# A change to a kernel

A Trainium2 kernel in raw Bass. Each change is traced through the code before it is run; then its result is given, and at the end why.

## The inputs

From the reference program:

~~~python
kernel_name = 'mk_recurrent_d1_jaxref_r8_241f96'
_drawn_inputs = setup_inputs
def setup_inputs(seed: int=0):
    np.random.seed(seed)
    _w = jnp.asarray
    def _L0_attn_setup():
        import jax, jax.numpy as jnp
        import numpy as np
        H = 512
        D = H // 4
        key = jax.random.key(seed)
        k1, k2, k3, k4, k5 = jax.random.split(key, 5)
        x = jax.random.normal(k1, (4, 512, H), dtype=jnp.float32)
        s_in = 1.0 / np.sqrt(H)
        Wqkv = jax.random.normal(k2, (H, 3 * D), dtype=jnp.float32) * s_in
        bqkv = jax.random.normal(k3, (3 * D,), dtype=jnp.float32) * 0.01
        Wo = jax.random.normal(k4, (D, H), dtype=jnp.float32) * (1.0 / np.sqrt(D))
        bo = jax.random.normal(k5, (H,), dtype=jnp.float32) * 0.01
        return {'x': x, 'Wqkv': Wqkv, 'bqkv': bqkv, 'Wo': Wo, 'bo': bo}
    _L0_attn_in = _L0_attn_setup()
    def _L0_ffn_setup():
        import jax, jax.numpy as jnp
        import numpy as np
        H = 512
        I = 1792
        G = 128
        def dequant(q, s, g=G):
            O, In = q.shape
            return (q.reshape(O, In // g, g).astype(s.dtype) * s[:, :, None]).reshape(O, In)
        key = jax.random.key(seed)
        ks = jax.random.split(key, 7)
        x = jax.random.normal(ks[0], (2, 256, H), dtype=jnp.float32)
        def mk_qlinear(kq, ksc, out_d, in_d):
            q = jax.random.randint(kq, (out_d, in_d), -8, 8, dtype=jnp.int32)
            s = jax.random.uniform(ksc, (out_d, in_d // G), dtype=jnp.float32, minval=0.005, maxval=0.02)
            return (q, s)
        gate_q, gate_s = mk_qlinear(ks[1], ks[2], I, H)
        up_q, up_s = mk_qlinear(ks[3], ks[4], I, H)
        down_q, down_s = mk_qlinear(ks[5], ks[6], H, I)
        return {'x': x, 'gate_q': gate_q, 'gate_s': gate_s, 'up_q': up_q, 'up_s': up_s, 'down_q': down_q, 'down_s': down_s}
    _L0_ffn_in = _L0_ffn_setup()
    _d = {'L0_attn_x': _L0_attn_in['x'], 'L0_attn_Wqkv': _L0_attn_in['Wqkv'], 'L0_attn_bqkv': _L0_attn_in['bqkv'], 'L0_attn_Wo': _L0_attn_in['Wo'], 'L0_attn_bo': _L0_attn_in['bo'], 'L0_ffn_gate_q': _L0_ffn_in['gate_q'], 'L0_ffn_gate_s': _L0_ffn_in['gate_s'], 'L0_ffn_up_q': _L0_ffn_in['up_q'], 'L0_ffn_up_s': _L0_ffn_in['up_s'], 'L0_ffn_down_q': _L0_ffn_in['down_q'], 'L0_ffn_down_s': _L0_ffn_in['down_s']}
    _x0 = _d['L0_attn_x']
    _d['L0_attn_x'] = jax.random.normal(jax.random.fold_in(jax.random.key(seed), 1), (1, 2048, 512), dtype=_x0.dtype)
    del _x0
    return _d
def setup_inputs(seed=0):
    import zlib
    import numpy as np
    out = dict(_drawn_inputs(seed))
    spreads = {}
    factors = {'L0_attn_bo': 2.688}
    for name, (base, spread) in spreads.items():
        noise = np.random.default_rng([zlib.crc32(name.encode()), seed]).standard_normal(out[name].shape)
        drawn = base * np.exp(spread * noise) if base else spread * noise
        out[name] = jnp.asarray(drawn.astype(out[name].dtype))
    for name, factor in factors.items():
        out[name] = (out[name] * factor).astype(out[name].dtype)
    return out
~~~

## The kernel

This version passes the check below. Parts that the changes do not touch are left out, as marked.

~~~python
from contextlib import ExitStack
import concourse.bass as bass
from concourse import mybir
F32 = mybir.dt.float32
F16 = mybir.dt.float16
BF16 = mybir.dt.bfloat16
I32 = mybir.dt.int32
ALU = mybir.AluOpType
ACT = mybir.ActivationFunctionType
AX_X = mybir.AxisListType.X
AX_XY = mybir.AxisListType.XY
ABSMAX = bass.bass_isa.ReduceOp.absmax
P = 128
ROWS = 2048
HID = 512
D = HID // 4
INNER = 1792
LN_EPS = 1e-5
HT = HID // P
OT = INNER // P
RT = ROWS // P
CHUNK = 512
NC = ROWS // CHUNK
TPC = CHUNK // P
HALF = 1024
NH = ROWS // HALF
X_EXP = 11
X_SCALE = float(2 ** X_EXP)
PROB_EXP = 8
SHIFT_EXP = 22
# ... lines 31 to 33 left out
SCALE_BITS = float((127 + 14 + 127) << 23)
INVERSE_BITS = float((127 + 127) << 23)
FULL = [("g", 0), ("u", 0), ("y", 0), ("g", 1), ("u", 1), ("y", 1),
        ("g", 2), ("u", 2), ("y", 2), ("g", 3), ("u", 3), ("y", 3)]
OPEN = [x for x in FULL if x[0] != "y"]
ACT_DRAINS = [("g", 0), ("u", 0), ("y", 1), ("y", 2), ("y", 3)]
DVE_DRAINS = [x for x in FULL if x not in ACT_DRAINS]
RING = 4
STEPS = NH * OT
MAX_ITEMS = [2, 1, 1, 2, 1, 0, 1, 1, 1, 1, 1, 2, 1, 1, 0, 0]
SHIFT_AT = 13
INVERT_AT = 4
OUT_AT = 12
LAG = 3
def before(step, of, opening):
    if isinstance(step, int) and step <= 2:
        return opening * step
    return (step - 2) * of + 2 * opening
def slot_of(step, at):
    if isinstance(step, int) and step < 2:
        return (step * len(OPEN) + at + 2) % (RING - 1)
    return at % RING
def products_before(step):
    return before(step, len(FULL), len(OPEN))
def act_drains_before(step):
    return before(step, len(ACT_DRAINS), 2)
def dve_drains_before(step):
    return before(step, len(DVE_DRAINS), 6)
def build(nc, x, xT, wqkv, bqkv, wo, bo, gate_q, gate_s, up_q, up_s, down_q, down_s, outT):
    ctx = ExitStack()
    with ctx:
        def sb(name, shape, dt, scope=ctx):
            return scope.enter_context(nc.sbuf_tensor(name, shape, dt))
        def pb(name, shape, dt, scope=ctx):
            return scope.enter_context(nc.psum_tensor(name, shape, dt))
        def sem(name):
            return ctx.enter_context(nc.semaphore(name))
# ... lines 71 to 74 left out
        attnT = sb("attnT", [P, HT, ROWS], F32)
# ... lines 76 to 78 left out
        gate_dq = sb("gate_dq", [P, OT, HT], F32)
        up_dq = sb("up_dq", [P, OT, HT], F32)
# ... lines 81 to 100 left out
        ysum = sb("ysum", [P, HT, ROWS], F32)
# ... lines 102 to 144 left out
        g32 = sb("g32", [P, 2, HALF], F32, ffn)
        u32 = sb("u32", [P, 2, HALF], F32, ffn)
        silu32 = sb("silu32", [P, HALF], F32, ffn)
        h32 = sb("h32", [P, 2, HALF], F32, ffn)
        h16 = sb("h16", [P, 2, 2, HALF], F16, ffn)
        x_res = sb("x_res", [P, HT, HALF], F32, ffn)
# ... lines 151 to 162 left out
        ffn_ps = pb("ffn_ps", [P, RING, 2, CHUNK], F32)
        names = """weights_landed wo_landed scales_landed residual_landed int4_landed
# ... lines 165 to 169 left out
            exp32_done exp16_done p_lo_ready pv_product p_summed sum_hi_ready sum_split sum_spread
            sum_inverted o_copied o_scaled o32_ready o_hi_ready o_lo_ready attn_product attn_stored
            dve_small ysum_zeroed ffn_product act_drained dve_drained silu_done h_ready h_hi_ready
            h_lo_ready y_added final_silu final_scaled final_ready""".split()
        s = {n: sem(n) for n in names}
        x_landed = [sem(f"x_landed_{c}") for c in range(NC)]
        def first(n):
            return isinstance(n, int) and n == 0
        block = ctx.enter_context(nc.Block())
        @block.sync
        def _(sp):
            xv = x.rearrange("(t p) h -> p t h", p=P)
            for c in range(NC):
                if c == 1:
                    sp.wait_ge(s["weights_landed"], 16)
                    sp.wait_ge(s["wo_landed"], 16)
                if c:
                    sp.wait_ge(x_landed[c - 1], 16)
                sp.dma_start(x_rows[:, c * TPC:(c + 1) * TPC, :],
                             xv[:, c * TPC:(c + 1) * TPC, :]).then_inc(x_landed[c], 16)
            xTv = xT.rearrange("(j p) r -> p j r", p=P)
            outv = outT.rearrange("(j p) r -> p j r", p=P)
            sp.wait_ge(s["attn_stored"], NC * HT)
            for half in range(NH):
                rows = slice(half * HALF, (half + 1) * HALF)
                if half:
                    sp.wait_ge(s["out_stored"], 16 * half * HT)
                sp.dma_start(x_res[:], xTv[:, :, rows]).then_inc(s["residual_landed"], 16)
                for j in range(HT):
                    sp.wait_ge(s["final_ready"], half * HT + j + 1)
                    sp.dma_start(outv[:, j, rows], x_res[:, j, :]).then_inc(s["out_stored"], 16)
            sp.wait_ge(s["out_stored"], 16 * NH * HT)
        @block.gpsimd
        def _(pool):
            nc.gpsimd.memset(ident[:], 0.0).then_inc(s["identity_zeroed"], 1)
            nc.gpsimd.memset(ones16[:], 1.0)
            nc.gpsimd.memset(shift_up[:], float(2 ** SHIFT_EXP)).then_inc(s["consts_ready"], 1)
            pool.wait_ge(s["identity_zeroed"], 1)
            nc.gpsimd.affine_select(out=ident[:], in_=ident[:], compare_op=ALU.not_equal, fill=1.0,
                                    base=0, pattern=[[-1, P]], channel_multiplier=1
                                    ).then_inc(s["identity_ready"], 1)
            pool.wait_ge(s["absmax_ready"], 1)
            nc.gpsimd.partition_all_reduce(absmax_all[:], absmax[:], P, ABSMAX
                                           ).then_inc(s["absmax_spread"], 1)
            for t in range(1, RT):
                if t % TPC == 0 or t == 1:
                    pool.wait_ge(s["moments_ready"], t // TPC + 1)
                if t >= 2 * TPC:
                    pool.wait_ge(s["xn_transposed"], t - 2 * TPC + 1)
                nc.gpsimd.tensor_scalar(xn16[:, t % (2 * TPC), 0, :], x_rows[:, t, :],
                                        x_mul[:, t:t + 1], x_add[:, t:t + 1],
                                        ALU.mult, ALU.add).then_inc(s["xn_hi_ready"], 1)
                if t < 2 * TPC:
                    continue
                pool.wait_ge(s["xn_hi_ready"], t)
                nc.gpsimd.tensor_scalar(x_rows[:, t, :], x_rows[:, t, :],
                                        x_mul[:, t:t + 1], x_add[:, t:t + 1],
                                        ALU.mult, ALU.add).then_inc(s["xn32_ready"], 1)
            for dst, src in ((gate16, gate_q), (up16, up_q), (down16, down_q)):
                pool.dma_start(dst[:], src).then_inc(s["int4_landed"], 16)
            pool.wait_ge(s["xn_lo_ready"], RT)
            nc.gpsimd.memset(ysum[:], 0.0).then_inc(s["ysum_zeroed"], 1)
            def sum_probabilities(n):
                for k in range(1, RT):
                    pool.wait_ge(s["exp32_done"], n * RT + k + 1)
                    if k == 1:
                        if not first(n):
                            pool.wait_ge(s["sum_split"], n)
                        total = p32[:, 0, :]
                    else:
                        pool.wait_ge(s["p_summed"], n * (RT - 1) + k - 1)
                        total = p_sum[:]
                    nc.gpsimd.tensor_tensor(p_sum[:], total, p32[:, k % 4, :], ALU.add
                                            ).then_inc(s["p_summed"], 1)
            sum_probabilities(0)
            with pool.Fori(1, NC) as n:
                sum_probabilities(n)
            def add(t, j, rows, drained):
                pool.wait_ge(s["act_drained"], drained)
                if not (isinstance(t, int) and t == 2):
                    pool.wait_ge(s["y_added"], (t - 3) * 3 + j)
                nc.gpsimd.tensor_tensor(ysum[:, j, rows], ysum[:, j, rows], y_part[:, j - 1, :],
                                        ALU.add).then_inc(s["y_added"], 1)
            def ffn_step(t, parity, half):
                with_y = half is not None
                if with_y:
                    rows = slice(half * HALF, (half + 1) * HALF)
                    add(t, 1, rows, act_drains_before(t) + 3)
                pool.wait_ge(s["h_hi_ready"], t)
                nc.gpsimd.tensor_tensor(h16[:, parity, 1, :], h32[:, parity, :],
                                        h16[:, parity, 0, :], ALU.subtract).then_inc(s["h_lo_ready"], 1)
                if with_y:
                    add(t, 2, rows, act_drains_before(t) + 4)
                    add(t, 3, rows, act_drains_before(t) + 5)
            def final_add(half, j):
                rows = slice(half * HALF, (half + 1) * HALF)
                pool.wait_ge(s["final_scaled"], half * HT + j + 1)
                pool.wait_ge(s["residual_landed"], 16 * (half + 1))
                xr = x_res[:, j, :] if isinstance(j, int) else \
                    x_res[:, bass.ds(j, 1), :].rearrange("p a r -> p (a r)")
                ys = ysum[:, j, rows] if isinstance(j, int) else \
                    ysum[:, bass.ds(j, 1), rows].rearrange("p a r -> p (a r)")
                nc.gpsimd.tensor_tensor(xr, ys, xr, ALU.add).then_inc(s["final_ready"], 1)
            ffn_step(1, 0, None)
            ffn_step(2, 1, 0)
            ffn_step(3, 0, 0)
            with pool.Fori(2, OT // 2) as pair:
                ffn_step(pair * 2, 1, 0)
                ffn_step(pair * 2 + 1, 0, 0)
            ffn_step(OT, 1, 0)
            ffn_step(OT + 1, 0, 0)
            with pool.Fori(0, HT) as j:
                ffn_step(j * 2 + OT + 2, 1, 1)
                ffn_step(j * 2 + OT + 3, 0, 1)
                final_add(0, j)
            with pool.Fori(OT // 2 + 1 + HT, OT) as pair:
                ffn_step(pair * 2, 1, 1)
                ffn_step(pair * 2 + 1, 0, 1)
            rows = slice((NH - 1) * HALF, NH * HALF)
            add(STEPS, 2, rows, act_drains_before(STEPS) + 1)
            add(STEPS, 3, rows, act_drains_before(STEPS) + 2)
            final_add(NH - 1, 0)
            final_add(NH - 1, 1)
        @block.scalar
        def _(act):
            act.dma_start(wqkv32[:], wqkv.rearrange("(i p) f -> p i f", p=P)
# ... lines 296 to 323 left out
            def store_v(c):
# ... lines 325 to 327 left out
                nc.scalar.activation(v16[:, 0, bass.ds(c * TPC, TPC), :],
                                     qkv_ps[:, 2, :].rearrange("p (t d) -> p t d", d=D), ACT.Copy,
                                     scale=qkv_unscale[:, 0:1]).then_inc(s["qkv_hi_ready"], 1)
                nc.scalar.activation(qkv32[:, 2, :], qkv_ps[:, 2, :], ACT.Copy,
                                     scale=qkv_unscale[:, 0:1]).then_inc(s["qkv32_ready"], 1)
# ... lines 333 to 373 left out
            def copy_o(m):
                act.wait_ge(s["pv_product"], (m + 1) * RT)
                if not first(m):
                    act.wait_ge(s["o_scaled"], m)
                nc.scalar.activation(o_raw[:], o_ps[:], ACT.Copy).then_inc(s["o_copied"], 1)
            def add_v_bias(m):
                act.wait_ge(s["o_scaled"], m + 1)
                if not first(m):
                    act.wait_ge(s["o_lo_ready"], m)
                    act.wait_ge(s["attn_product"], m * HT)
                args = dict(bias=bqkv_sc[:, 2:3])
                nc.scalar.activation(o32[:], o_norm[:], ACT.Identity, **args).then_inc(s["o32_ready"], 1)
                nc.scalar.activation(o16[:, 0, :], o_norm[:], ACT.Identity, **args
                                     ).then_inc(s["o_hi_ready"], 1)
            def store_attention(m, j):
                act.wait_ge(s["attn_product"], m * HT + j + 1)
                nc.scalar.activation(attnT[:, j, bass.ds(m * CHUNK, CHUNK)], tail_ps[:], ACT.Identity,
                                     scale=attn_unscale[:, 0:1], bias=bo_col[:, j:j + 1]
                                     ).then_inc(s["attn_stored"], 1)
# ... lines 393 to 404 left out
            with act.Fori(1, NC) as n:
                attention(n, True)
            def drain(t, order, item, dst, scale):
                act.wait_ge(s["ffn_product"], products_before(t) + order.index(item) + 1)
                src = ffn_ps[:, slot_of(t, order.index(item)), :, :]
                nc.scalar.activation(dst.rearrange("p (a b) -> p a b", b=CHUNK), src, ACT.Copy,
                                     scale=scale).then_inc(s["act_drained"], 1)
            def start_sums(t, order, parity, tile):
                if not (isinstance(t, int) and t < 2):
                    act.wait_ge(s["h_ready"], t - 1)
                drain(t, order, ("g", 0), g32[:, parity, :], gate_dq[:, bass.ds(tile, 1), 0])
                drain(t, order, ("u", 0), u32[:, parity, :], up_dq[:, bass.ds(tile, 1), 0])
            def silu_of(t, parity):
                act.wait_ge(s["dve_drained"], dve_drains_before(t + 1) - 1)
                if not first(t):
                    act.wait_ge(s["h_ready"], t)
                nc.scalar.activation(silu32[:], g32[:, parity, :], ACT.Silu).then_inc(s["silu_done"], 1)
            def h_hi(t, parity):
                act.wait_ge(s["h_ready"], t + 1)
                if not (isinstance(t, int) and t < 2):
                    act.wait_ge(s["ffn_product"], products_before(t + 1))
                nc.scalar.activation(h16[:, parity, 0, :], h32[:, parity, :], ACT.Copy
                                     ).then_inc(s["h_hi_ready"], 1)
            def y_drain(t, order, tile, j):
                if not (isinstance(t, int) and t == 2):
                    act.wait_ge(s["y_added"], (t - 3) * 3 + j)
                drain(t, order, ("y", j), y_part[:, j - 1, :], down_dq[:, j, bass.ds(tile, 1)])
            def ffn_step(t, parity, tile, y_tile):
                start_sums(t, FULL, parity, tile)
                y_drain(t, FULL, y_tile, 1)
                h_hi(t - 1, 1 - parity)
                y_drain(t, FULL, y_tile, 2)
                silu_of(t, parity)
                y_drain(t, FULL, y_tile, 3)
            def final_silu(half, j):
                rows = slice(half * HALF, (half + 1) * HALF)
                nc.scalar.activation(ysum[:, bass.ds(j, 1), rows], ysum[:, bass.ds(j, 1), rows],
                                     ACT.Silu).then_inc(s["final_silu"], 1)
            copy_o(NC - 1)
            act.wait_ge(s["p_summed"], NC * (RT - 1))
            start_sums(0, OPEN, 0, 0)
            add_v_bias(NC - 1)
            silu_of(0, 0)
            start_sums(1, OPEN, 1, 1)
            for j in range(2):
                store_attention(NC - 1, j)
            h_hi(0, 0)
            for j in range(2, HT):
                store_attention(NC - 1, j)
            silu_of(1, 1)
            ffn_step(2, 0, 2, 0)
            ffn_step(3, 1, 3, 1)
# ... lines 457 to 459 left out
            ffn_step(OT, 0, 0, OT - 2)
            ffn_step(OT + 1, 1, 1, OT - 1)
            with act.Fori(0, HT) as j:
                act.wait_ge(s["y_added"], 3 * OT)
                act.wait_ge(s["dve_drained"], dve_drains_before(OT + 1) + 1)
                final_silu(0, j)
                ffn_step(j * 2 + OT + 2, 0, j * 2 + 2, j * 2)
                ffn_step(j * 2 + OT + 3, 1, j * 2 + 3, j * 2 + 1)
            with act.Fori(OT // 2 + 1 + HT, OT) as pair:
                ffn_step(pair * 2, 0, pair * 2 - OT, pair * 2 - OT - 2)
                ffn_step(pair * 2 + 1, 1, pair * 2 + 1 - OT, pair * 2 - OT - 1)
            h_hi(STEPS - 1, 1)
            for i, j in enumerate((2, 3)):
                act.wait_ge(s["y_added"], (STEPS - 3) * 3 + j)
                act.wait_ge(s["ffn_product"], products_before(STEPS) + i + 1)
                nc.scalar.activation(y_part[:, j - 1, :].rearrange("p (a b) -> p a b", b=CHUNK),
                                     ffn_ps[:, j, :, :], ACT.Copy, scale=down_dq[:, j, OT - 2:OT - 1]
                                     ).then_inc(s["act_drained"], 1)
            for j in range(HT):
                act.wait_ge(s["dve_drained"], dve_drains_before(STEPS) + 2 + j + 1)
                final_silu(NH - 1, j)
        @block.vector
        def _(dve):
            small = [0]
            def chain(op):
                small[0] += 1
                op.then_inc(s["dve_small"], 1)
                dve.wait_ge(s["dve_small"], small[0])
            def statistics(c):
                dve.wait_ge(x_landed[c], 16)
                for t in range(c * TPC, (c + 1) * TPC):
                    last = nc.vector.bn_stats(bn6[:, t, :], x_rows[:, t, :])
                last.then_inc(s["stats_ready"], 1)
# ... lines 493 to 543 left out
            def reduce_scores(n, item):
                dve.wait_ge(s["max_product"], n * RT + item + 1)
                nc.vector.reduce_max(max_parts[:, item % 4, item // 4:item // 4 + 1],
                                     max_ps[:, item % 2, :], AX_X).then_inc(s["max_reduced"], 1)
# ... lines 548 to 637 left out
            def p_lo(n, k):
                dve.wait_ge(s["exp16_done"], n * RT + k + 1)
                nc.vector.tensor_tensor(p16[:, k % 4, 1, :], p32[:, k % 4, :], p16[:, k % 4, 0, :],
                                        ALU.subtract).then_inc(s["p_lo_ready"], 1)
            def split_sum(m):
                dve.wait_ge(s["p_summed"], (m + 1) * (RT - 1))
                if not first(m):
                    dve.wait_ge(s["sum_spread"], m)
                nc.vector.tensor_copy(p_sum16[:, 0, :], p_sum[:]).then_inc(s["sum_hi_ready"], 1)
                dve.wait_ge(s["sum_hi_ready"], m + 1)
                nc.vector.tensor_tensor(p_sum16[:, 1, :], p_sum[:], p_sum16[:, 0, :], ALU.subtract
                                        ).then_inc(s["sum_split"], 1)
            def invert_sum(m, j):
                dve.wait_ge(s["sum_spread"], m + 1)
                part = slice(j * P, (j + 1) * P)
                nc.vector.reciprocal(inv_sum[:, part], tail_ps[:, part]).then_inc(s["sum_inverted"], 1)
            def scale_o(m):
                dve.wait_ge(s["o_copied"], m + 1)
                dve.wait_ge(s["sum_inverted"], (m + 1) * TPC)
                if not first(m):
                    dve.wait_ge(s["o_hi_ready"], m)
                nc.vector.tensor_tensor(o_norm[:], o_raw[:], inv_sum[:], ALU.mult
                                        ).then_inc(s["o_scaled"], 1)
            def split_o(m):
                dve.wait_ge(s["o_hi_ready"], m + 1)
                nc.vector.tensor_tensor(o16[:, 1, :], o32[:], o16[:, 0, :], ALU.subtract
                                        ).then_inc(s["o_lo_ready"], 1)
# ... lines 665 to 688 left out
            attention(NC - 1, True, False)
            def accumulate(t, order, item, dst, scale):
                dve.wait_ge(s["ffn_product"], products_before(t) + order.index(item) + 1)
                dst = dst.rearrange("p (a b) -> p a b", b=CHUNK)
                nc.vector.scalar_tensor_tensor(dst, ffn_ps[:, slot_of(t, order.index(item)), :, :], scale,
                                               dst, ALU.mult, ALU.add).then_inc(s["dve_drained"], 1)
            def make_h(t, parity):
                dve.wait_ge(s["silu_done"], t + 1)
                dve.wait_ge(s["dve_drained"], dve_drains_before(t + 1))
                if not (isinstance(t, int) and t < 2):
                    dve.wait_ge(s["h_lo_ready"], t - 1)
                nc.vector.tensor_tensor(h32[:, parity, :], silu32[:], u32[:, parity, :], ALU.mult
                                        ).then_inc(s["h_ready"], 1)
            def gate_up(t, order, parity, tile, g, done):
                if g == 1:
                    dve.wait_ge(s["act_drained"], act_drains_before(t) + 1)
                else:
                    dve.wait_ge(s["dve_drained"], done + 2 * g - 3)
                accumulate(t, order, ("g", g), g32[:, parity, :], gate_dq[:, bass.ds(tile, 1), g])
                if g == 1:
                    dve.wait_ge(s["act_drained"], act_drains_before(t) + 2)
                else:
                    dve.wait_ge(s["dve_drained"], done + 2 * g - 2)
                accumulate(t, order, ("u", g), u32[:, parity, :], up_dq[:, bass.ds(tile, 1), g])
            def ffn_step(t, parity, tile, y_tile, half):
                rows = slice(half * HALF, (half + 1) * HALF)
                if isinstance(t, int) and t == 2:
                    dve.wait_ge(s["ysum_zeroed"], 1)
                else:
                    dve.wait_ge(s["dve_drained"], dve_drains_before(t) - 6)
                accumulate(t, FULL, ("y", 0), ysum[:, 0, rows], down_dq[:, 0, bass.ds(y_tile, 1)])
                for g in range(1, HT):
                    gate_up(t, FULL, parity, tile, g, dve_drains_before(t) + 1)
                make_h(t, parity)
            def final_scale(half, j):
                rows = slice(half * HALF, (half + 1) * HALF)
                dve.wait_ge(s["final_silu"], half * HT + j + 1)
                ys = ysum[:, bass.ds(j, 1), rows]
                nc.vector.tensor_tensor(ys, ys, attnT[:, bass.ds(j, 1), rows], ALU.mult
                                        ).then_inc(s["final_scaled"], 1)
            split_sum(NC - 1)
            gate_up(0, OPEN, 0, 0, 1, 0)
            for j in range(TPC):
                invert_sum(NC - 1, j)
            scale_o(NC - 1)
            gate_up(0, OPEN, 0, 0, 2, 0)
            gate_up(0, OPEN, 0, 0, 3, 0)
            split_o(NC - 1)
            make_h(0, 0)
            for g in range(1, HT):
                gate_up(1, OPEN, 1, 1, g, dve_drains_before(1))
            make_h(1, 1)
            ffn_step(2, 0, 2, 0, 0)
            ffn_step(3, 1, 3, 1, 0)
            with dve.Fori(2, OT // 2) as pair:
                ffn_step(pair * 2, 0, pair * 2, pair * 2 - 2, 0)
                ffn_step(pair * 2 + 1, 1, pair * 2 + 1, pair * 2 - 1, 0)
            ffn_step(OT, 0, 0, OT - 2, 0)
            ffn_step(OT + 1, 1, 1, OT - 1, 0)
            with dve.Fori(0, HT) as j:
                ffn_step(j * 2 + OT + 2, 0, j * 2 + 2, j * 2, 1)
                final_scale(0, j)
                ffn_step(j * 2 + OT + 3, 1, j * 2 + 3, j * 2 + 1, 1)
            with dve.Fori(OT // 2 + 1 + HT, OT) as pair:
                ffn_step(pair * 2, 0, pair * 2 - OT, pair * 2 - OT - 2, 1)
                ffn_step(pair * 2 + 1, 1, pair * 2 + 1 - OT, pair * 2 - OT - 1, 1)
            rows = slice((NH - 1) * HALF, NH * HALF)
            def close(product, j, tile, sums):
                dve.wait_ge(s["ffn_product"], products_before(STEPS) + product + 1)
                dve.wait_ge(s[sums[0]], sums[1])
                dst = ysum[:, j, rows].rearrange("p (a b) -> p a b", b=CHUNK)
                nc.vector.scalar_tensor_tensor(dst, ffn_ps[:, j, :, :], down_dq[:, j, tile:tile + 1],
                                               dst, ALU.mult, ALU.add).then_inc(s["dve_drained"], 1)
            done = dve_drains_before(STEPS)
            close(2, 0, OT - 2, ("dve_drained", done - 6))
            close(3, 1, OT - 2, ("y_added", 3 * (STEPS - 3) + 1))
            dve.wait_ge(s["h_hi_ready"], STEPS)
            nc.vector.tensor_tensor(h16[:, 1, 1, :], h32[:, 1, :], h16[:, 1, 0, :], ALU.subtract
                                    ).then_inc(s["h_lo_ready"], 1)
            summed = 3 * (STEPS - 2)
            for j, sums in enumerate((("dve_drained", done + 1), ("dve_drained", done + 2),
                                      ("y_added", summed + 1), ("y_added", summed + 2))):
                close(4 + j, j, OT - 1, sums)
            for j in range(HT):
                final_scale(NH - 1, j)
            for j in (2, 3):
                dve.wait_ge(s["final_scaled"], (NH - 1) * HT + j + 1)
                dve.wait_ge(s["residual_landed"], 16 * NH)
                dve.wait_ge(s["final_ready"], (NH - 1) * HT + j)
                nc.vector.tensor_tensor(x_res[:, j, :], ysum[:, j, rows], x_res[:, j, :], ALU.add
                                        ).then_inc(s["final_ready"], 1)
        @block.tensor
        def _(pe):
            PAIRS = ((0, 0), (0, 1), (1, 0))
# ... lines 783 to 862 left out
            def weighted_values(n, k):
                if k == 0 and first(n):
                    pe.wait_ge(s["qkv_lo_ready"], 3 * NC)
                pe.wait_ge(s["p_lo_ready"], n * RT + k + 1)
                if k == 0 and not first(n):
                    pe.wait_ge(s["o_copied"], n)
                for i, (a, b) in enumerate(PAIRS):
                    last = nc.tensor.matmul(o_ps[:], v16[:, a, k, :], p16[:, k % 4, b, :],
                                            start=(k == 0 and i == 0), stop=(k == RT - 1 and i == 2))
                last.then_inc(s["pv_product"], 1)
            def spread_sum(m):
                pe.wait_ge(s["sum_split"], m + 1)
                if not first(m):
                    pe.wait_ge(s["attn_stored"], m * HT)
                for part in range(2):
                    last = nc.tensor.matmul(tail_ps[:], ones16[:], p_sum16[:, part, :],
                                            start=(part == 0), stop=(part == 1))
                last.then_inc(s["sum_spread"], 1)
            def attention_out(m, j):
                if j == 0:
                    pe.wait_ge(s["o_lo_ready"], m + 1)
                else:
                    pe.wait_ge(s["attn_stored"], m * HT + j)
                for i, (a, b) in enumerate(PAIRS):
                    last = nc.tensor.matmul(tail_ps[:], wo16[:, a, j * P:(j + 1) * P], o16[:, b, :],
                                            start=(i == 0), stop=(i == 2))
                last.then_inc(s["attn_product"], 1)
# ... lines 890 to 910 left out
            for k in range(RT - LAG, RT):
                weighted_values(NC - 1, k)
            def drained(t, order, at):
                item = order[at]
                if item in ACT_DRAINS:
                    own = [x for x in ACT_DRAINS if x in order].index(item)
                    pe.wait_ge(s["act_drained"], act_drains_before(t) + own + 1)
                else:
                    own = [x for x in order if x in DVE_DRAINS].index(item)
                    pe.wait_ge(s["dve_drained"], dve_drains_before(t) + own + 1)
            def gate_up_product(t, order, at, tile, rows):
                kind, g = order[at]
                w16 = gate16 if kind == "g" else up16
                for half in range(2):
                    r0 = rows + half * CHUNK
                    for part in range(2):
                        last = nc.tensor.matmul(ffn_ps[:, slot_of(t, at), half, :],
                                                w16[:, g, bass.ds(tile * P, P)],
                                                xnT[:, part, g, r0:r0 + CHUNK],
                                                start=(part == 0), stop=(part == 1))
                last.then_inc(s["ffn_product"], 1)
            def down_product(slot, j, tile, h_parity):
                for half in range(2):
                    for part in range(2):
                        last = nc.tensor.matmul(
                            ffn_ps[:, slot, half, :],
                            down16[:, bass.ds(tile, 1), j * P:(j + 1) * P].rearrange("p a b -> p (a b)"),
                            h16[:, h_parity, part, half * CHUNK:(half + 1) * CHUNK],
                            start=(part == 0), stop=(part == 1))
                last.then_inc(s["ffn_product"], 1)
            def opening_step(t, at):
                n = t * len(OPEN) + at - (RING - 1)
                if n >= 0:
                    drained(n // len(OPEN), OPEN, n % len(OPEN))
                gate_up_product(t, OPEN, at, t, 0)
            def ffn_step(t, parity, tile, y_tile, rows):
                for at in range(len(FULL)):
                    if at >= RING:
                        drained(t, FULL, at - RING)
                    elif isinstance(t, int) and t == 2:
                        if at < RING - 1:
                            drained(1, OPEN, len(OPEN) - (RING - 1) + at)
                        else:
                            pe.wait_ge(s["attn_stored"], NC * HT)
                    else:
                        drained(t - 1, FULL, len(FULL) + at - RING)
                    kind, j = FULL[at]
                    if kind != "y":
                        gate_up_product(t, FULL, at, tile, rows)
                        continue
                    if j == 0:
                        pe.wait_ge(s["h_lo_ready"], t - 1)
                    down_product(at % RING, j, y_tile, parity)
            pe.wait_ge(s["int4_landed"], 3 * 16)
# ... lines 965 to 969 left out
            spread_sum(NC - 1)
            for at in range(3, len(OPEN)):
                opening_step(0, at)
            opening_step(1, 0)
            opening_step(1, 1)
            for j in range(HT):
                attention_out(NC - 1, j)
                opening_step(1, 2 + j)
            opening_step(1, 6)
            opening_step(1, 7)
            ffn_step(2, 0, 2, 0, 0)
            ffn_step(3, 1, 3, 1, 0)
            with pe.Fori(2, OT // 2) as pair:
# ... lines 983 to 989 left out
            for j in (2, 3, 0, 1):
                if j == 2:
                    pe.wait_ge(s["h_lo_ready"], STEPS - 1)
                drained(STEPS - 1, FULL, len(FULL) + j - RING)
                down_product(j, j, OT - 2, 0)
            pe.wait_ge(s["h_lo_ready"], STEPS)
            for j in range(HT):
                if j < 2:
                    pe.wait_ge(s["dve_drained"], dve_drains_before(STEPS) + j + 1)
                else:
                    pe.wait_ge(s["act_drained"], act_drains_before(STEPS) + j - 1)
                down_product(j, j, OT - 1, 1)
def kernel(L0_attn_x, L0_attn_Wqkv, L0_attn_bqkv, L0_attn_Wo, L0_attn_bo, L0_ffn_gate_q,
# ... lines 1003 to 1006 left out
    def columns(a, width):
        a = np.asarray(a).reshape(-1, P, width)
        return a.transpose(1, 0, 2)
    def grouped(q):
        q = np.asarray(q)
        return q.T.reshape(-1, P, q.shape[0]).transpose(1, 0, 2)
# ... lines 1013 to 1023 left out
    args = [nc.dram_tensor(name, a.shape, mybir.dt.from_np(a.dtype), kind="ExternalInput").ap()
            for name, a in arrays.items()]
    out = nc.dram_tensor("outT", (HID, ROWS), F32, kind="ExternalOutput").ap()
# ... lines 1027 to 1030 left out
~~~

## The check

Each version is built for the chip and then run in the instruction-level simulator with its race detector on. The run must end, and the outputs must be finite and agree with the reference within bounds. A version can fail by a data race, a semaphore race, a deadlock, NaN or inf, wrong values, a read of memory that it has not written, or a refusal by the build. The simulator fills memory that was never written with NaN and refuses most reads of bytes that still belong to an earlier tile.

## Change 1, to the kernel above

~~~diff
--- before.py
+++ after.py
@@ -35,9 +35,9 @@
 INVERSE_BITS = float((127 + 127) << 23)
 FULL = [("g", 0), ("u", 0), ("y", 0), ("g", 1), ("u", 1), ("y", 1),
         ("g", 2), ("u", 2), ("y", 2), ("g", 3), ("u", 3), ("y", 3)]
-OPEN = [x for x in FULL if x[0] != "y"]
 ACT_DRAINS = [("g", 0), ("u", 0), ("y", 1), ("y", 2), ("y", 3)]
-DVE_DRAINS = [x for x in FULL if x not in ACT_DRAINS]
+OPEN = [("g", 0), ("u", 0), ("g", 1), ("g", 3), ("u", 1), ("u", 3), ("g", 2), ("u", 2)]
+OPEN_ACT_DRAINS = [("g", 0), ("u", 0), ("g", 3), ("u", 3)]
 RING = 4
 STEPS = NH * OT
 MAX_ITEMS = [2, 1, 1, 2, 1, 0, 1, 1, 1, 1, 1, 2, 1, 1, 0, 0]
@@ -56,9 +56,9 @@
 def products_before(step):
     return before(step, len(FULL), len(OPEN))
 def act_drains_before(step):
-    return before(step, len(ACT_DRAINS), 2)
+    return before(step, len(ACT_DRAINS), len(OPEN_ACT_DRAINS))
 def dve_drains_before(step):
-    return before(step, len(DVE_DRAINS), 6)
+    return before(step, len(FULL) - len(ACT_DRAINS), len(OPEN) - len(OPEN_ACT_DRAINS))
 def build(nc, x, xT, wqkv, bqkv, wo, bo, gate_q, gate_s, up_q, up_s, down_q, down_s, outT):
     ctx = ExitStack()
     with ctx:
@@ -170,9 +170,10 @@
             exp32_done exp16_done p_lo_ready pv_product p_summed sum_hi_ready sum_split sum_spread
             sum_inverted o_copied o_scaled o32_ready o_hi_ready o_lo_ready attn_product attn_stored
             dve_small ysum_zeroed ffn_product act_drained dve_drained silu_done h_ready h_hi_ready
-            h_lo_ready y_added final_silu final_scaled final_ready""".split()
+            h_lo_ready y_added final_silu final_scaled final_ready last_ready opening_added""".split()
         s = {n: sem(n) for n in names}
         x_landed = [sem(f"x_landed_{c}") for c in range(NC)]
+        last_group = ysum[:, 0:2, (NH - 1) * HALF:]
         def first(n):
             return isinstance(n, int) and n == 0
         block = ctx.enter_context(nc.Block())
@@ -196,7 +197,10 @@
                     sp.wait_ge(s["out_stored"], 16 * half * HT)
                 sp.dma_start(x_res[:], xTv[:, :, rows]).then_inc(s["residual_landed"], 16)
                 for j in range(HT):
-                    sp.wait_ge(s["final_ready"], half * HT + j + 1)
+                    if half == NH - 1 and j == HT - 1:
+                        sp.wait_ge(s["last_ready"], 1)
+                    else:
+                        sp.wait_ge(s["final_ready"], half * HT + j + 1)
                     sp.dma_start(outv[:, j, rows], x_res[:, j, :]).then_inc(s["out_stored"], 16)
             sp.wait_ge(s["out_stored"], 16 * NH * HT)
         @block.gpsimd
@@ -263,14 +267,25 @@
                     add(t, 3, rows, act_drains_before(t) + 5)
             def final_add(half, j):
                 rows = slice(half * HALF, (half + 1) * HALF)
-                pool.wait_ge(s["final_scaled"], half * HT + j + 1)
+                pool.wait_ge(s["final_scaled"], (half * HT + j) * 2 + 2)
                 pool.wait_ge(s["residual_landed"], 16 * (half + 1))
                 xr = x_res[:, j, :] if isinstance(j, int) else \
                     x_res[:, bass.ds(j, 1), :].rearrange("p a r -> p (a r)")
                 ys = ysum[:, j, rows] if isinstance(j, int) else \
                     ysum[:, bass.ds(j, 1), rows].rearrange("p a r -> p (a r)")
                 nc.gpsimd.tensor_tensor(xr, ys, xr, ALU.add).then_inc(s["final_ready"], 1)
+            def add_last_group(t):
+                for i, dst in enumerate((g32, u32)):
+                    pool.wait_ge(s["act_drained"], act_drains_before(t) + 3 + i)
+                    pool.wait_ge(s["dve_drained"], dve_drains_before(t) + 3 + i)
+                    nc.gpsimd.tensor_tensor(dst[:, t % 2, :], dst[:, t % 2, :], last_group[:, i, :],
+                                            ALU.add).then_inc(s["opening_added"], 1)
+            add_last_group(0)
             ffn_step(1, 0, None)
+            add_last_group(1)
+            pool.wait_ge(s["opening_added"], 4)
+            nc.gpsimd.memset(last_group, 0.0).then_inc(s["ysum_zeroed"], 1)
+            pool.wait_ge(s["ysum_zeroed"], 2)
             ffn_step(2, 1, 0)
             ffn_step(3, 0, 0)
             with pool.Fori(2, OT // 2) as pair:
@@ -278,18 +293,20 @@
                 ffn_step(pair * 2 + 1, 0, 0)
             ffn_step(OT, 1, 0)
             ffn_step(OT + 1, 0, 0)
+            ffn_step(OT + 2, 1, 1)
+            ffn_step(OT + 3, 0, 1)
             with pool.Fori(0, HT) as j:
-                ffn_step(j * 2 + OT + 2, 1, 1)
-                ffn_step(j * 2 + OT + 3, 0, 1)
+                ffn_step(j * 2 + OT + 4, 1, 1)
                 final_add(0, j)
-            with pool.Fori(OT // 2 + 1 + HT, OT) as pair:
+                ffn_step(j * 2 + OT + 5, 0, 1)
+            with pool.Fori(OT // 2 + 2 + HT, OT) as pair:
                 ffn_step(pair * 2, 1, 1)
                 ffn_step(pair * 2 + 1, 0, 1)
             rows = slice((NH - 1) * HALF, NH * HALF)
             add(STEPS, 2, rows, act_drains_before(STEPS) + 1)
             add(STEPS, 3, rows, act_drains_before(STEPS) + 2)
-            final_add(NH - 1, 0)
-            final_add(NH - 1, 1)
+            for j in range(HT - 1):
+                final_add(NH - 1, j)
         @block.scalar
         def _(act):
             act.dma_start(wqkv32[:], wqkv.rearrange("(i p) f -> p i f", p=P)
@@ -415,7 +432,10 @@
                 drain(t, order, ("g", 0), g32[:, parity, :], gate_dq[:, bass.ds(tile, 1), 0])
                 drain(t, order, ("u", 0), u32[:, parity, :], up_dq[:, bass.ds(tile, 1), 0])
             def silu_of(t, parity):
-                act.wait_ge(s["dve_drained"], dve_drains_before(t + 1) - 1)
+                if isinstance(t, int) and t < 2:
+                    act.wait_ge(s["opening_added"], 2 * t + 1)
+                else:
+                    act.wait_ge(s["dve_drained"], dve_drains_before(t + 1) - 1)
                 if not first(t):
                     act.wait_ge(s["h_ready"], t)
                 nc.scalar.activation(silu32[:], g32[:, parity, :], ACT.Silu).then_inc(s["silu_done"], 1)
@@ -429,28 +449,44 @@
                 if not (isinstance(t, int) and t == 2):
                     act.wait_ge(s["y_added"], (t - 3) * 3 + j)
                 drain(t, order, ("y", j), y_part[:, j - 1, :], down_dq[:, j, bass.ds(tile, 1)])
-            def ffn_step(t, parity, tile, y_tile):
+            def final_silu(half, j):
+                rows = slice(half * HALF, (half + 1) * HALF)
+                nc.scalar.activation(ysum[:, bass.ds(j, 1), rows], ysum[:, bass.ds(j, 1), rows],
+                                     ACT.Silu).then_inc(s["final_silu"], 1)
+            def ffn_step(t, parity, tile, y_tile, final=None):
                 start_sums(t, FULL, parity, tile)
+                if final is not None:
+                    final_silu(0, final)
                 y_drain(t, FULL, y_tile, 1)
                 h_hi(t - 1, 1 - parity)
                 y_drain(t, FULL, y_tile, 2)
                 silu_of(t, parity)
                 y_drain(t, FULL, y_tile, 3)
-            def final_silu(half, j):
-                rows = slice(half * HALF, (half + 1) * HALF)
-                nc.scalar.activation(ysum[:, bass.ds(j, 1), rows], ysum[:, bass.ds(j, 1), rows],
-                                     ACT.Silu).then_inc(s["final_silu"], 1)
             copy_o(NC - 1)
             act.wait_ge(s["p_summed"], NC * (RT - 1))
+            act.wait_ge(s["ysum_zeroed"], 1)
+            def drain_last_group(t, i):
+                if t:
+                    act.wait_ge(s["opening_added"], 1 + i)
+                kind, dq = (("g", gate_dq), ("u", up_dq))[i]
+                act.wait_ge(s["ffn_product"], products_before(t) + OPEN.index((kind, HT - 1)) + 1)
+                nc.scalar.activation(last_group[:, i, :].rearrange("p (a b) -> p a b", b=CHUNK),
+                                     ffn_ps[:, slot_of(t, OPEN.index((kind, HT - 1))), :, :],
+                                     ACT.Copy, scale=dq[:, t, HT - 1:HT]
+                                     ).then_inc(s["act_drained"], 1)
             start_sums(0, OPEN, 0, 0)
+            drain_last_group(0, 0)
+            drain_last_group(0, 1)
+            start_sums(1, OPEN, 1, 1)
             add_v_bias(NC - 1)
             silu_of(0, 0)
-            start_sums(1, OPEN, 1, 1)
-            for j in range(2):
-                store_attention(NC - 1, j)
+            drain_last_group(1, 0)
+            store_attention(NC - 1, 0)
+            drain_last_group(1, 1)
+            store_attention(NC - 1, 1)
             h_hi(0, 0)
-            for j in range(2, HT):
-                store_attention(NC - 1, j)
+            store_attention(NC - 1, 2)
+            store_attention(NC - 1, 3)
             silu_of(1, 1)
             ffn_step(2, 0, 2, 0)
             ffn_step(3, 1, 3, 1)
@@ -460,11 +496,10 @@
             ffn_step(OT, 0, 0, OT - 2)
             ffn_step(OT + 1, 1, 1, OT - 1)
             with act.Fori(0, HT) as j:
+                ffn_step(j * 2 + OT + 2, 0, j * 2 + 2, j * 2)
                 act.wait_ge(s["y_added"], 3 * OT)
                 act.wait_ge(s["dve_drained"], dve_drains_before(OT + 1) + 1)
-                final_silu(0, j)
-                ffn_step(j * 2 + OT + 2, 0, j * 2 + 2, j * 2)
-                ffn_step(j * 2 + OT + 3, 1, j * 2 + 3, j * 2 + 1)
+                ffn_step(j * 2 + OT + 3, 1, j * 2 + 3, j * 2 + 1, final=j)
             with act.Fori(OT // 2 + 1 + HT, OT) as pair:
                 ffn_step(pair * 2, 0, pair * 2 - OT, pair * 2 - OT - 2)
                 ffn_step(pair * 2 + 1, 1, pair * 2 + 1 - OT, pair * 2 - OT - 1)
@@ -694,7 +729,10 @@
                                                dst, ALU.mult, ALU.add).then_inc(s["dve_drained"], 1)
             def make_h(t, parity):
                 dve.wait_ge(s["silu_done"], t + 1)
-                dve.wait_ge(s["dve_drained"], dve_drains_before(t + 1))
+                if isinstance(t, int) and t < 2:
+                    dve.wait_ge(s["opening_added"], 2 * t + 2)
+                else:
+                    dve.wait_ge(s["dve_drained"], dve_drains_before(t + 1))
                 if not (isinstance(t, int) and t < 2):
                     dve.wait_ge(s["h_lo_ready"], t - 1)
                 nc.vector.tensor_tensor(h32[:, parity, :], silu32[:], u32[:, parity, :], ALU.mult
@@ -710,7 +748,14 @@
                 else:
                     dve.wait_ge(s["dve_drained"], done + 2 * g - 2)
                 accumulate(t, order, ("u", g), u32[:, parity, :], up_dq[:, bass.ds(tile, 1), g])
-            def ffn_step(t, parity, tile, y_tile, half):
+            def final_scale(half, j, parts=(0, 1)):
+                dve.wait_ge(s["final_silu"], half * HT + j + 1)
+                for part in parts:
+                    rows = slice(half * HALF + part * CHUNK, half * HALF + (part + 1) * CHUNK)
+                    ys = ysum[:, bass.ds(j, 1), rows]
+                    nc.vector.tensor_tensor(ys, ys, attnT[:, bass.ds(j, 1), rows], ALU.mult
+                                            ).then_inc(s["final_scaled"], 1)
+            def ffn_step(t, parity, tile, y_tile, half, final=None):
                 rows = slice(half * HALF, (half + 1) * HALF)
                 if isinstance(t, int) and t == 2:
                     dve.wait_ge(s["ysum_zeroed"], 1)
@@ -719,24 +764,21 @@
                 accumulate(t, FULL, ("y", 0), ysum[:, 0, rows], down_dq[:, 0, bass.ds(y_tile, 1)])
                 for g in range(1, HT):
                     gate_up(t, FULL, parity, tile, g, dve_drains_before(t) + 1)
+                if final is not None:
+                    final_scale(0, final[0], (final[1],))
                 make_h(t, parity)
-            def final_scale(half, j):
-                rows = slice(half * HALF, (half + 1) * HALF)
-                dve.wait_ge(s["final_silu"], half * HT + j + 1)
-                ys = ysum[:, bass.ds(j, 1), rows]
-                nc.vector.tensor_tensor(ys, ys, attnT[:, bass.ds(j, 1), rows], ALU.mult
-                                        ).then_inc(s["final_scaled"], 1)
             split_sum(NC - 1)
             gate_up(0, OPEN, 0, 0, 1, 0)
-            for j in range(TPC):
-                invert_sum(NC - 1, j)
+            invert_sum(NC - 1, 0)
+            invert_sum(NC - 1, 1)
+            gate_up(0, OPEN, 0, 0, 2, 0)
+            invert_sum(NC - 1, 2)
+            invert_sum(NC - 1, 3)
             scale_o(NC - 1)
-            gate_up(0, OPEN, 0, 0, 2, 0)
-            gate_up(0, OPEN, 0, 0, 3, 0)
+            gate_up(1, OPEN, 1, 1, 1, dve_drains_before(1))
             split_o(NC - 1)
             make_h(0, 0)
-            for g in range(1, HT):
-                gate_up(1, OPEN, 1, 1, g, dve_drains_before(1))
+            gate_up(1, OPEN, 1, 1, 2, dve_drains_before(1))
             make_h(1, 1)
             ffn_step(2, 0, 2, 0, 0)
             ffn_step(3, 1, 3, 1, 0)
@@ -745,11 +787,12 @@
                 ffn_step(pair * 2 + 1, 1, pair * 2 + 1, pair * 2 - 1, 0)
             ffn_step(OT, 0, 0, OT - 2, 0)
             ffn_step(OT + 1, 1, 1, OT - 1, 0)
+            ffn_step(OT + 2, 0, 2, 0, 1)
+            ffn_step(OT + 3, 1, 3, 1, 1)
             with dve.Fori(0, HT) as j:
-                ffn_step(j * 2 + OT + 2, 0, j * 2 + 2, j * 2, 1)
-                final_scale(0, j)
-                ffn_step(j * 2 + OT + 3, 1, j * 2 + 3, j * 2 + 1, 1)
-            with dve.Fori(OT // 2 + 1 + HT, OT) as pair:
+                ffn_step(j * 2 + OT + 4, 0, j * 2 + 4, j * 2 + 2, 1, final=(j, 0))
+                ffn_step(j * 2 + OT + 5, 1, j * 2 + 5, j * 2 + 3, 1, final=(j, 1))
+            with dve.Fori(OT // 2 + 2 + HT, OT) as pair:
                 ffn_step(pair * 2, 0, pair * 2 - OT, pair * 2 - OT - 2, 1)
                 ffn_step(pair * 2 + 1, 1, pair * 2 + 1 - OT, pair * 2 - OT - 1, 1)
             rows = slice((NH - 1) * HALF, NH * HALF)
@@ -760,23 +803,24 @@
                 nc.vector.scalar_tensor_tensor(dst, ffn_ps[:, j, :, :], down_dq[:, j, tile:tile + 1],
                                                dst, ALU.mult, ALU.add).then_inc(s["dve_drained"], 1)
             done = dve_drains_before(STEPS)
-            close(2, 0, OT - 2, ("dve_drained", done - 6))
-            close(3, 1, OT - 2, ("y_added", 3 * (STEPS - 3) + 1))
             dve.wait_ge(s["h_hi_ready"], STEPS)
             nc.vector.tensor_tensor(h16[:, 1, 1, :], h32[:, 1, :], h16[:, 1, 0, :], ALU.subtract
                                     ).then_inc(s["h_lo_ready"], 1)
+            close(2, 0, OT - 2, ("dve_drained", done - 6))
+            close(3, 1, OT - 2, ("y_added", 3 * (STEPS - 3) + 1))
             summed = 3 * (STEPS - 2)
-            for j, sums in enumerate((("dve_drained", done + 1), ("dve_drained", done + 2),
-                                      ("y_added", summed + 1), ("y_added", summed + 2))):
-                close(4 + j, j, OT - 1, sums)
-            for j in range(HT):
-                final_scale(NH - 1, j)
-            for j in (2, 3):
-                dve.wait_ge(s["final_scaled"], (NH - 1) * HT + j + 1)
-                dve.wait_ge(s["residual_landed"], 16 * NH)
-                dve.wait_ge(s["final_ready"], (NH - 1) * HT + j)
-                nc.vector.tensor_tensor(x_res[:, j, :], ysum[:, j, rows], x_res[:, j, :], ALU.add
-                                        ).then_inc(s["final_ready"], 1)
+            close(4, 0, OT - 1, ("dve_drained", done + 1))
+            close(5, 1, OT - 1, ("dve_drained", done + 2))
+            final_scale(NH - 1, 0)
+            close(6, 2, OT - 1, ("y_added", summed + 1))
+            final_scale(NH - 1, 1)
+            close(7, 3, OT - 1, ("y_added", summed + 2))
+            final_scale(NH - 1, 2)
+            final_scale(NH - 1, 3)
+            dve.wait_ge(s["final_scaled"], NH * HT * 2)
+            dve.wait_ge(s["residual_landed"], 16 * NH)
+            nc.vector.tensor_tensor(x_res[:, HT - 1, :], ysum[:, HT - 1, rows], x_res[:, HT - 1, :],
+                                    ALU.add).then_inc(s["last_ready"], 1)
         @block.tensor
         def _(pe):
             PAIRS = ((0, 0), (0, 1), (1, 0))
@@ -911,12 +955,11 @@
             for k in range(RT - LAG, RT):
                 weighted_values(NC - 1, k)
             def drained(t, order, at):
-                item = order[at]
-                if item in ACT_DRAINS:
-                    own = [x for x in ACT_DRAINS if x in order].index(item)
-                    pe.wait_ge(s["act_drained"], act_drains_before(t) + own + 1)
+                item, by_act = order[at], ACT_DRAINS if order is FULL else OPEN_ACT_DRAINS
+                if item in by_act:
+                    pe.wait_ge(s["act_drained"], act_drains_before(t) + by_act.index(item) + 1)
                 else:
-                    own = [x for x in order if x in DVE_DRAINS].index(item)
+                    own = [x for x in order if x not in by_act].index(item)
                     pe.wait_ge(s["dve_drained"], dve_drains_before(t) + own + 1)
             def gate_up_product(t, order, at, tile, rows):
                 kind, g = order[at]
@@ -970,13 +1013,12 @@
             spread_sum(NC - 1)
             for at in range(3, len(OPEN)):
                 opening_step(0, at)
-            opening_step(1, 0)
-            opening_step(1, 1)
+            for at in range(5):
+                opening_step(1, at)
             for j in range(HT):
                 attention_out(NC - 1, j)
-                opening_step(1, 2 + j)
-            opening_step(1, 6)
-            opening_step(1, 7)
+                if j + 5 < len(OPEN):
+                    opening_step(1, 5 + j)
             ffn_step(2, 0, 2, 0, 0)
             ffn_step(3, 1, 3, 1, 0)
             with pe.Fori(2, OT // 2) as pair:
~~~

### Trace

1. Hunks, in order.
- `OPEN` becomes g0,u0,g1,g3,u1,u3,g2,u2. `OPEN_ACT_DRAINS` is new, and the opening counts become 4 ACT and 4 DVE per step.
- `last_ready` and `opening_added` are added. `last_group` aliases `ysum[:, 0:2, 1024:]`.
- SP waits on `last_ready` for the last store.
- Pool gets `add_last_group`, a memset of `last_group`, a shifted `final_add`, and three last adds instead of two.
- ACT gets `drain_last_group`, changed silu waits, and `final_silu` moved inside odd steps.
- DVE gets a `final_scale` in two parts, moved into steps, and a reordered opening. In the tail, the last h_lo subtract moves ahead of `close(2, ...)` and `close(3, ...)`.
- PE gets a new `drained` lookup and a new interleaving with `attention_out`.

2. Opening counts. `products_before` is 0, 8, 16. ACT and DVE drains are each 0, 4, 8. ACT drains g0,u0,g3,u3 in code order, matching `by_act.index`. DVE drains g1,u1,g2,u2, and `own` filters OPEN into that same order. Slots are (8t+at+2)%3. For t=2, `drained(1, OPEN, 5 + at)` names slots 0,1,2 for at=0,1,2. The counts agree.

3. Can the opening deadlock? PE at=3..7 of step 0 wait for g0, u0, g1, g3, u1 to be drained. ACT drains g3 and u3 before `start_sums(1)`. DVE drains g1,u1, inverts two parts, then takes g2,u2, needing at=6 and 7. PE step 1 at=0..4 waits for u3, g2, u2, g0, u0. `start_sums(1)` precedes `add_v_bias`, so g0,u0 of step 1 do not depend on o. `scale_o` needs inverted sums and `o_copied`; its third wait, `o_hi_ready`, is for the chunk before. `attention_out(1)` waits for `attn_stored` one higher. ACT reaches that after draining g3 of step 1, whose product (at=3) is already issued. `attention_out(2)` needs the store after u3 (at=5), issued after `attention_out(0)`. `attention_out(3)` needs store 2, which follows `h_hi(0)`, which needs `make_h(0)`; that needs `opening_added` 2 and silu 1. Every needed item comes earlier, so there is no cycle.

4. Is `last_group` safe? ACT first waits `ysum_zeroed` 1. The step 1 drain waits `opening_added` 1+i, which is Pool's read of the same row. Pool's add waits act_drained before(t)+3+i and dve_drained before(t)+3+i, covering g3/g2 and u3/u2. `silu_of(0)` waits 1, `make_h(0)` waits 2; step 1 uses 3 and 4. Pool waits `opening_added` 4 before the memset, then `ysum_zeroed` 2 before its later work. DVE first writes half 1 at step 16, far behind h_lo values that Pool issues after that wait, by way of PE's products. Operands are SBUF for Pool, and ACT's drains read the PSUM. This closes.

5. Loops. OT=14, STEPS=28. DVE and Pool run steps 16 and 17, then j=0..3 gives 18..25, then Fori(13,14) gives 26,27. ACT runs 16..23, then 24..27. DVE tile j*2+4 at t=18 is 4, which is t-14; its y_tile 2 is t-16. At j=3 the odd step is 25 with tile 11 and y_tile 9. The indices are right.

6. Could `final_add(0, j)` block a cycle? It waits `final_scaled` 2j+2, produced in DVE step 19+2j, while Pool has finished step 18+2j. For j=0, t=19: PE's y0 needs h_lo_ready 18, and Pool step 18 gives 18. ACT's `y_drain(19, j)` needs y_added 48+j, given by Pool step 18. DVE reaches g3,u3 and the scale without Pool's step 19. `final_silu(0,0)` is in ACT step 17. There is no cycle.

7. Output tail. `final_ready` is now incremented by Pool only: 4 + 3 = 7, and SP waits 5, 6, 7 and then `last_ready`. Final silu for j waits dve_drained done+3+j, met by `close(4+j)`. `final_scale(1,0)` sits after close(5), and silu 0 needs only close(4). `close(6)` needs y_added 79 and `close(7)` 80; Pool's `add(STEPS, 2)` and `add(STEPS, 3)` give these, the step adds making 26*3=78. The last add waits `final_scaled` 16 and residual 32. This closes.

8. Last h_lo subtract. `h_lo_ready` has two incrementing engines. Pool's `ffn_step(t)` gives count t for t=1..27. DVE gives the 28th. PE waits `h_lo_ready` at `STEPS - 1` = 27 before the tail's down products reading `h16[:, 0, ...]`, and at 28 before those reading `h16[:, 1, ...]`. Previously DVE first ran `close(2, ...)`, waiting ffn_product at products_before(28)+3. Those products lie behind PE's wait for 27, which only Pool's 27 increments could meet then. So the removed predecessor ordered DVE's increment after Pool's 27th.

9. Does anything still order it? Now DVE only waits `h_hi_ready` 28. ACT's `h_hi(27)` waits h_ready 28 and products_before(28).
- DVE `make_h(27)` waits h_lo_ready 26, plus silu 28 and dve_drained.
- PE step 27 waits h_lo_ready 26 at its y0; its other waits are on ACT and DVE drains.
- ACT step 27's `y_drain` waits y_added 72+j, at most 75. This is `add(26, 3)` in Pool step 26, after Pool's 26th h_lo and before the 27th.
- ACT's y_added waits 77 and 78 come after `h_hi(STEPS - 1, 1)`.
- DVE's y_added 76 is in `close(3, ...)`, now after the subtract.
None reaches Pool's 27th increment, which follows `add(27, 1)` and the `h_hi_ready` 27 wait.

10. Consequence. With Pool late, the count is 26, DVE's increment makes it 27, and PE's wait for 27 passes. PE would then read `h16[:, 0, 1, :]` while Pool still writes it. On a usual schedule Pool's subtract comes earlier, since its input is ready one step before, so values may come out right. The increment still has no order against Pool's, and the wait for 27 can be met by either engine's.

11. Left out are PE's loop lines and the attention parts. PE's step waits are in its printed `ffn_step`, so the finding does not hang on them.

12. Ranking: the shared `h_lo_ready` semaphore is the only fault found. It is structural, present on every schedule for a detector that follows ordering, while the data race behind it needs an unlucky schedule. Forecast: a semaphore race at PE's wait for `STEPS - 1`, or at DVE's unordered increment.

Verdict before the run: it fails with a semaphore race (chance of passing: 7 in 100).

### Result

The version failed with a semaphore race.

~~~text
SemaphoreRace: DVE (I-2893) increments semaphore 165:h_lo_ready from 27 to 28 and is not ordered after PE (I-5067)'s wait for it >= 27, which can be met by Pool (I-560) (incremented it to 27) and also by this update: on hardware the wait may pass after either.
~~~

## Trying a fix

Steps 8 and 9 found this fault: Pool (I-560) makes `h_lo_ready` 27, DVE (I-2893) makes it 28 unordered, and PE (I-5067) waits for 27. The repair tried here orders DVE's increment after Pool's 27th: DVE gets its own wait for `STEPS - 1` before the moved subtract.

~~~diff
--- before.py
+++ after.py
@@ -804,4 +804,5 @@
                                                dst, ALU.mult, ALU.add).then_inc(s["dve_drained"], 1)
             done = dve_drains_before(STEPS)
+            dve.wait_ge(s["h_lo_ready"], STEPS - 1)
             dve.wait_ge(s["h_hi_ready"], STEPS)
             nc.vector.tensor_tensor(h16[:, 1, 1, :], h32[:, 1, :], h16[:, 1, 0, :], ALU.subtract
~~~

Only Pool can bring the count to 27, so DVE's increment to 28 now follows every increment that PE's wait counts. The new wait should not deadlock: Pool's 27th subtract needs ACT's `h_hi(26, 0)` and first y drain of step 27, neither of which needs the tail closes. The subtract still stands before both closes. The remaining risk is a second fault in the reordered opening or output tail that the first one hid. Chance of passing: 88 in 100.

The patched version passed the check.

The run confirms that DVE's wait for `STEPS - 1` removes the race and that the rest of change 1 passes with it; the patched version was not run on a chip. This cures the fault. It gives up the overlap of DVE's last subtract with Pool's 27th, but keeps the subtract ahead of both closes. Moving the subtract back behind `close(2, ...)` would also mend it, at the cost of that part.

## Why change 1 failed

The rule comes from the message: an increment that a wait did not count, yet could be met by, must be ordered after that wait or after the increments that it counted. Before the change, `close(2, ...)` supplied the order, waiting for `ffn_product` 331. A chip could be harmed: PE could read `h16[:, 0, 1, :]` before Pool has written it (not run). The Trainium skill's architecture page states that engines synchronize only through semaphores.

The trace in hindsight. The verdict before the run was right. Steps 8 and 9 decided it, and both hold. The failing run confirms steps 8 to 10 on the missing order; no run showed the wrong values of step 10. The patched version ran to its end, which bears out steps 3 and 6 on the absence of a deadlock, and step 12 on there being no other fault that this check finds. Step 11 sets the left-out lines aside, and the finding does not rest on them.

To carry over. When a change moves an incrementing instruction ahead of others on its engine, list the waits it no longer follows. If another engine also increments that semaphore, check for every lower wait on it that the moved increment is still ordered after that wait, or after the increments that the wait counts.
